# A change to a kernel

A Trainium2 kernel in raw Bass. Each change is traced through the code before it is run; then its result is given, and at the end why.

## The inputs

From the reference program:

~~~python
kernel_name = 'mk_adj_preln_d4_adj_r2_9004e2'
~~~

The reference program's inputs, by name, type and shape:

~~~text
x: float32 [16, 512, 128]
adj: float32 [16, 512, 512]
L0_gnn_W: float32 [128, 128]
L0_gnn_bias: float32 [128]
L0_gnn_prelu_a: float32 []
L1_gnn_gamma: float32 [128]
L1_gnn_beta: float32 [128]
L1_gnn_W_self: float32 [128, 128]
L1_gnn_W_neigh: float32 [128, 128]
L2_gnn_Wq: float32 [128, 128]
L2_gnn_Wk: float32 [128, 128]
L2_gnn_Wv: float32 [128, 128]
L2_gnn_Wo: float32 [128, 128]
L2_gnn_bo: float32 [128]
L3_gnn_w_se: float32 [3, 128]
L3_gnn_b_se: float32 [3]
L3_gnn_conv1_w: float32 [128, 128, 1]
L3_gnn_bn1_g: float32 [128]
L3_gnn_bn1_b: float32 [128]
L3_gnn_bn1_m: float32 [128]
L3_gnn_bn1_v: float32 [128]
L3_gnn_conv2_w: float32 [128, 128, 17]
L3_gnn_bn2_g: float32 [128]
L3_gnn_bn2_b: float32 [128]
L3_gnn_bn2_m: float32 [128]
L3_gnn_bn2_v: float32 [128]
L3_gnn_w_msg: float32 [128, 128]
L3_gnn_b_msg: float32 [128]
L3_gnn_w_ih: float32 [384, 256]
L3_gnn_b_ih: float32 [384]
L3_gnn_w_hh: float32 [384, 128]
L3_gnn_b_hh: float32 [384]
~~~

## The kernel

This version passes the check below. Parts that the changes do not touch are left out, as marked.

~~~python
from contextlib import ExitStack
import concourse.bass as bass
from concourse import mybir
F32 = mybir.dt.float32
BF16 = mybir.dt.bfloat16
ALU = mybir.AluOpType
ACT = mybir.ActivationFunctionType
AX = mybir.AxisListType
P = 128
B, N, D = 16, 512, 128
NT = N // P
HEADS, HD = 8, 16
HW = 32
TAPS = 17
PAD = TAPS // 2
EPS = 1e-5
ADJ_EPS = 1e-6
Q_PARTS = [0, 0, 1, 0, 2, 1]
K_PARTS = [0, 1, 0, 2, 0, 1]
SPLITS = len(Q_PARTS)
SCORE_ROWS = SPLITS * HD
MAX_ROWS = 3
NSE = 3
DIST_SQ = SPLITS * NSE
(GAMMA, BETA, PRELU, BN1G, BN1B, BN1M, BN1V, BN2G, BN2B, BN2M, BN2V, BIH, BHH) = (
    0, 1, 2, 3, 4, 5, 6, 7, 8, 9, 10, 11, 14)
NPAR = 17
SLOTS = 50
MAXES = 16
EXPS = 16
PROBS_LAG, USE_LAG = 1, 2
SLOT = dict(
    max0=3, turnM0=15, splitM0=16, max1=18, turnM1=30, splitM1=31, exp0=24, exp1=36,
    stats0=0, shift0=2, relu0=3, turn0=5, hT0=6, seq=7, colsum=7, seqcopy=8, agg=9, gcn=13, x1=14, degrs=16,
    shift1=16, relu1=17, stats2=19, turn2=22, xnT=23, uv=24, uscale=25, vcopy=26, lap=27, softin=31, soft=32,
    x2=34, shift3=36, relu3=37, turn3=39, hT3=40, qk=41, qkcopy=42, v=42, vcopy3=43, split=43,
    outT=1, norm=2, turnY=3, yT=4, proj=5, x3=6, shift4=8, relu4=9, turn4=10, hT4=11, conv1=12, conv1relu=13,
    emb=13, conv2=14, turnE=15, copyE=16, dist=17, near=18, nmp=22, nmpT=24, xconv=31, gru=33, gates=34,
    hidden=37, nin=38, new=40, back=42, x4=43,
)
def unit(slot, first):
    n = slot - first
    k = (2 * n + 2) // 3
    return k if 0 <= k < 8 and 3 * k // 2 == n else None
class Graph:
    def __init__(self, c, turn=None):
        self.c, self.turn = c, turn
        self.par = c % 2
    def __add__(self, k):
        return Graph(self.c + k, self.turn)
    def __sub__(self, k):
        return Graph(self.c - k, self.turn)
    def index(self):
        return self.c if self.turn is None else self.turn * 2 + self.c
    def count(self, per, k=0):
        first = per * self.c + k
        if self.turn is None:
            return max(first, 0)
        assert first > 0
        return self.turn * (2 * per) + first
    def loads(self, k=1):
        half = self.c // 2 + k
        if self.turn is None:
            return max(16 * half, 0)
        assert half > 0
        return self.turn * 16 + 16 * half
def wait(eng, sem, value):
    if isinstance(value, int) and value <= 0:
        return
    eng.wait_ge(sem, value)
def wait_alone(eng, sem, value, passed):
    if isinstance(value, int) and value <= 0:
        return
    eng.wait_ge(sem, value)
    eng.sem_inc(passed, 1)
def pipeline(eng, iteration):
    iteration(Graph(0), None, None)
    iteration(Graph(1), Graph(0), None)
    iteration(Graph(2), Graph(1), Graph(0))
    with eng.Fori(0, (B - 4) // 2) as turn:
        iteration(Graph(3, turn), Graph(2, turn), Graph(1, turn))
        iteration(Graph(4, turn), Graph(3, turn), Graph(2, turn))
    iteration(Graph(B - 1), Graph(B - 2), Graph(B - 3))
    iteration(None, Graph(B - 1), Graph(B - 2))
    iteration(None, None, Graph(B - 1))
def build(nc, x, adj_t, weights, rows, params, conv2, out):
    ctx = ExitStack()
    with ctx:
        def sb(name, shape, dt=F32):
            return ctx.enter_context(nc.sbuf_tensor(name, shape, dt))
        def ps(name, shape):
            return ctx.enter_context(nc.psum_tensor(name, shape, F32))
        def sem(name):
            return ctx.enter_context(nc.semaphore(name))
        wt = sb("wt", [P, 6, D])
        w_lap = sb("w_lap", [P, 2, D])
        w_self = sb("w_self", [P, D])
        w_emb = sb("w_emb", [P, D + NSE])
        w_gru = sb("w_gru", [P, 3, 3 * D])
        w_conv2 = sb("w_conv2", [P, TAPS, D])
        row = sb("row", [P, 3 * D + NSE])
        par = sb("par", [P, NPAR])
        bn_scale = sb("bn_scale", [P, 2])
        bn_shift = sb("bn_shift", [P, 2])
# ... lines 105 to 110 left out
        x_in = sb("x_in", [P, 2, NT, D])
        adj_T = sb("adj_T", [P, 2, NT, N])
        f_stat = sb("f_stat", [P, NT, 6])
        f_mom = sb("f_mom", [P, NT, 2])
        f_var = sb("f_var", [P, NT])
        f_rstd = sb("f_rstd", [P, NT])
        f_shift = sb("f_shift", [P, NT])
        f_h = sb("f_h", [P, NT, D])
        f_z = sb("f_z", [P, NT, D])
        f_hT = sb("f_hT", [P, N])
        seq = sb("seq", [P, NT, D + 1])
        gcn_pre = sb("gcn_pre", [P, NT, D])
        x1 = sb("x1", [P, NT, D])
# ... lines 124 to 129 left out
        v_lap = sb("v_lap", [P, NT, D])
        pre = sb("pre", [P, NT, D])
        soft = sb("soft", [P, NT, D])
        junk = sb("junk", [P, NT, N], BF16)
        x2 = sb("x2", [P, NT, D])
        x2b = sb("x2b", [P, 2, NT, D])
        qf = sb("qf", [P, N])
        kf = sb("kf", [P, N])
        q_part = sb("q_part", [P, 3, N], BF16)
        k_part = sb("k_part", [P, 3, N], BF16)
# ... lines 140 to 145 left out
        ex = sb("ex", [P, 3, 2, N])
        pr = sb("pr", [P, 3, 2, N])
        o_T = sb("o_T", [P, 2, N])
        r_sum = sb("r_sum", [P, 2, NT, 4])
        y = sb("y", [P, NT, D])
        y_T = sb("y_T", [P, N])
        x3 = sb("x3", [P, NT, D])
        t_stat = sb("t_stat", [P, NT, 6])
        t_mom = sb("t_mom", [P, NT, 2])
        t_var = sb("t_var", [P, NT])
        t_rstd = sb("t_rstd", [P, NT])
        t_shift = sb("t_shift", [P, NT])
        t_h = sb("t_h", [P, NT, D])
        t_hT = sb("t_hT", [P, N])
        conv_in = sb("conv_in", [P, N + 2 * PAD])
        emb = sb("emb", [P, NT, D + NSE])
        msg = sb("msg", [P, NT, D])
        s_rest = sb("s_rest", [P, 2, NT, NSE])
# ... lines 164 to 171 left out
        mask_T = sb("mask_T", [P, NT, N])
        near = sb("near", [P, NT, N])
        nmp_T = sb("nmp_T", [P, N])
        xconv_T = sb("xconv_T", [P, N])
        t_r = sb("t_r", [P, N])
        t_z = sb("t_z", [P, N])
        h_n = sb("h_n", [P, N])
        n_T = sb("n_T", [P, N])
        new_T = sb("new_T", [P, N])
        x4 = sb("x4", [P, NT, D])
        q_dram = nc.dram_tensor("q_dram", [2, 3, P, N], BF16).ap()
        k_dram = nc.dram_tensor("k_dram", [2, 3, P, N], BF16).ap()
        p_max = ps("p_max", [P, 2, N])
        p_exp = ps("p_exp", [P, 2, N])
        p_out = ps("p_out", [P, N])
        p_conv = ps("p_conv", [P, N])
        p_f = ps("p_f", [P, 2, N])
# ... lines 189 to 191 left out
        s_const = sem("constants_ready")
        s_bn = sem("bn_folded")
        s_bnv = sem("bn_var")
        s_x = [sem("x_loaded0"), sem("x_loaded1")]
        s_adj = [sem("adj_loaded0"), sem("adj_loaded1")]
        s_mask = sem("mask_loaded")
        s_fstat = sem("f_stats")
        s_fmom = sem("f_moments")
        s_fvar = sem("f_var_eps")
        s_frstd = sem("f_rstd")
        s_fshift = sem("f_shift")
        s_fh = sem("f_relu_h")
        s_fz = sem("f_scaled_z")
        s_fturn = sem("f_turned")
# ... lines 206 to 212 left out
        s_x1 = sem("x1_ready")
# ... lines 214 to 236 left out
        s_qs = sem("q_split")
        s_ks = sem("k_split")
        s_qd = sem("q_written")
        s_kd = sem("k_written")
# ... lines 241 to 266 left out
        s_thT = sem("t_hT_ready")
        s_c1 = sem("conv1_product")
        s_cin = sem("conv2_in")
        s_c2 = sem("conv2_product")
        s_embp = sem("embedding_product")
        s_emb = sem("embedding_biased")
        s_msg = sem("messages_ready")
# ... lines 274 to 286 left out
        s_gn = sem("gate_n_product")
# ... lines 288 to 298 left out
        s_passed_sp = sem("sp_waits_passed")
        s_passed_pool = sem("pool_waits_passed")
        s_passed_dve = sem("dve_waits_passed")
        s_out = [sem("stored0"), sem("stored1")]
        W0, WQ, WK, WV, WO, WC1 = range(6)
        N_WEIGHTS = 6 + 3 + 2 + 3 + 1 + 2
        N_CONST = 13
        def head_rows(t, group):
            return [group * 4 + (t % 2) * 2 + b for b in range(2)]
        block = ctx.enter_context(nc.Block())
        @block.sync
        def _(sp):
            for n, k in enumerate((0, 3, 4, 5, 6, 7)):
                sp.dma_start(wt[:, n, :], weights[k]).then_inc(s_weights, 16)
            sp.dma_start(w_self[:, :], weights[1]).then_inc(s_weights, 16)
            sp.dma_start(w_lap[:, 0, :], weights[2]).then_inc(s_weights, 16)
            sp.dma_start(w_emb[:, 0:D], weights[8]).then_inc(s_weights, 16)
            sp.dma_start(w_emb[:, D:D + NSE], rows[:, 3 * D + NSE:3 * D + 2 * NSE]).then_inc(s_weights, 16)
            sp.dma_start(row[:, :], rows[:, 0:3 * D + NSE]).then_inc(s_weights, 16)
            for k in range(3):
                sp.dma_start(w_gru[:, k, :].rearrange("p (a n) -> p a n", a=3),
                             weights[9 + 3 * k:12 + 3 * k].rearrange("a p n -> p a n")).then_inc(s_weights, 16)
            sp.dma_start(par[:, :], params).then_inc(s_weights, 16)
            sp.dma_start(w_conv2[:, 0:9, :], conv2[0:9].rearrange("k p n -> p k n")).then_inc(s_weights, 16)
            sp.dma_start(w_conv2[:, 9:TAPS, :], conv2[9:TAPS].rearrange("k p n -> p k n")).then_inc(s_weights, 16)
            def iteration(front, att, tail):
                if front:
                    wait_alone(sp, s_x1, (front - 2).count(1, 1), s_passed_sp)
                    sp.dma_start(x_in[:, front.par, :, :],
                                 x[front.index()].rearrange("(t p) d -> p t d", p=P)).then_inc(s_x[front.par], 16)
                    wait_alone(sp, s_pr, (front - 2).count(EXPS, EXPS), s_passed_sp)
                    sp.dma_start(adj_T[:, front.par, :, :],
                                 adj_t[front.index()].rearrange("(t p) n -> p t n", p=P)).then_inc(s_adj[front.par], 16)
                if tail:
                    wait_alone(sp, s_nm, tail.count(NT), s_passed_sp)
                    sp.dma_start(mask_T[:, :, :],
                                 adj_t[tail.index()].rearrange("(t p) n -> p t n", p=P)).then_inc(s_mask, 16)
                for group in range(2):
                    if att:
                        wait_alone(sp, s_mpart, att.count(10, 5 * (group + 1)), s_passed_sp)
                        for j in range(MAX_ROWS):
                            sp.dma_start(q_st[SCORE_ROWS + j:SCORE_ROWS + j + 1, att.par, 4 * group:4 * group + 4, :],
                                         max_part[:, group, j, :]).then_inc(s_mrow[group], 16)
                if front:
                    wait_alone(sp, s_qs, front.count(4, 4), s_passed_sp)
                    sp.dma_start(q_dram[front.par].rearrange("a p n -> p a n"), q_part[:, :, :]).then_inc(s_qd, 16)
                    wait_alone(sp, s_ks, front.count(4, 4), s_passed_sp)
                    sp.dma_start(k_dram[front.par].rearrange("a p n -> p a n"), k_part[:, :, :]).then_inc(s_kd, 16)
                    wait_alone(sp, s_ep, (front - 2).count(EXPS, EXPS), s_passed_sp)
                    wait_alone(sp, s_qd, front.count(16, 16), s_passed_sp)
                    for s, part in enumerate(Q_PARTS):
                        sp.dma_start(q_st[HD * s:HD * s + HD, front.par, :, :],
                                     q_dram[front.par, part].rearrange("(h d) n -> d h n", d=HD)
                                     ).then_inc(s_qst[front.par], 16)
                    wait_alone(sp, s_kd, front.count(16, 16), s_passed_sp)
                    for s, part in enumerate(K_PARTS):
                        sp.dma_start(k_st[HD * s:HD * s + HD, front.par, :, :],
                                     k_dram[front.par, part].rearrange("(h d) n -> d h n", d=HD)
                                     ).then_inc(s_kst[front.par], 16)
                if tail:
                    wait_alone(sp, s_x4, tail.count(1, 1), s_passed_sp)
                    sp.dma_start(out[tail.index()].rearrange("(t p) d -> p t d", p=P),
                                 x4[:, :, :]).then_inc(s_out[tail.par], 16)
            pipeline(sp, iteration)
            for parity in range(2):
                sp.wait_ge(s_out[parity], 16 * (B // 2))
        @block.gpsimd
        def _(pool):
# ... lines 367 to 378 left out
            pool.wait_ge(s_const, 8)
            pool.memset(k_st[SCORE_ROWS:P, :, :, :], 1.0).then_inc(s_const, 1)
            pool.wait_ge(s_const, 9)
            pool.memset(conv_in[:, :], 0.0).then_inc(s_const, 1)
            pool.memset(dl[:, :, :], 0.0).then_inc(s_const, 1)
            pool.memset(dr[:, :, :], 0.0).then_inc(s_const, 1)
            pool.wait_ge(s_const, 12)
            pool.memset(dr[:, :, DIST_SQ:DIST_SQ + 3], 0.0).then_inc(s_const, 1)
            pool.wait_ge(s_weights, 16 * N_WEIGHTS)
            pool.tensor_tensor(w_lap[:, 1, :], w_self[:, :], w_lap[:, 0, :], ALU.add).then_inc(s_bn, 1)
# ... lines 389 to 391 left out
            def inverse_root(var, mom, out_, s_mom, s_var, s_rstd, value):
                wait_alone(pool, s_mom, value, s_passed_pool)
                pool.tensor_scalar(var[:, :], mom[:, :, 1], EPS, None, ALU.add).then_inc(s_var, 1)
                pool.wait_ge(s_var, value)
                pool.tensor_tensor(out_[:, :], var[:, :], half_pow[:, 0:NT], ALU.pow).then_inc(s_rstd, 1)
            def iteration(front, att, tail):
                for slot in range(SLOTS):
                    if front:
                        for k, step in enumerate(("stats0", "x1", "stats2", "x2")):
                            if slot == SLOT[step]:
                                inverse_root(f_var, f_mom, f_rstd, s_fmom, s_fvar, s_frstd, front.count(4, k + 1))
                        if slot == SLOT["gcn"]:
                            pool.wait_ge(s_dfl, front.count(1, 1))
                            pool.tensor_tensor(deg_pow[:, :], deg_floor[:, :], half_pow[:, :], ALU.pow
                                               ).then_inc(s_dpow, 1)
                        if slot == SLOT["stats2"]:
                            pool.wait_ge(s_frstd, front.count(4, 3))
                            wait_alone(pool, s_fturn, front.count(3), s_passed_pool)
                            for t in range(NT):
                                last = pool.tensor_scalar(f_z[:, t, :], f_h[:, t, :], f_mom[:, t, 0:1],
                                                          f_rstd[:, t:t + 1], ALU.subtract, ALU.mult)
                            last.then_inc(s_fz, 1)
                        if slot == SLOT["x2"]:
                            pool.wait_ge(s_x2, front.count(1, 1))
                            wait(pool, s_x3, (front - 2).count(1, 1))
                            pool.tensor_tensor(x2b[:, front.par, :, :], x2[:, :, :],
                                               row[:, D:2 * D].unsqueeze(1).to_broadcast([P, NT, D]), ALU.add
                                               ).then_inc(s_x2b, 1)
                        if slot == SLOT["split"]:
                            pool.wait_ge(s_kf, front.count(1, 1))
                            wait_alone(pool, s_kd, front.count(16), s_passed_pool)
                            pool.tensor_scalar(k_part[:, 0, :], kf[:, :], 1.0, None, ALU.mult).then_inc(s_ks, 1)
                            pool.wait_ge(s_ks, front.count(4, 1))
                            pool.tensor_tensor(kf[:, :], kf[:, :], k_part[:, 0, :], ALU.subtract).then_inc(s_ks, 1)
                            wait_alone(pool, s_ks, front.count(4, 2), s_passed_pool)
                            pool.tensor_scalar(k_part[:, 1, :], kf[:, :], 1.0, None, ALU.mult).then_inc(s_ks, 1)
                            pool.wait_ge(s_ks, front.count(4, 3))
                            pool.tensor_tensor(k_part[:, 2, :], kf[:, :], k_part[:, 1, :], ALU.subtract
                                               ).then_inc(s_ks, 1)
                    if tail:
                        if slot == SLOT["x3"]:
                            inverse_root(t_var, t_mom, t_rstd, s_tmom, s_tvar, s_trstd, tail.count(1, 1))
                        if slot in (SLOT["near"], SLOT["near"] + 2):
                            pool.wait_ge(s_mask, tail.count(16, 16))
                            for t in range(slot - SLOT["near"], slot - SLOT["near"] + 2):
                                pool.wait_ge(s_near, tail.count(NT, t + 1))
                                pool.tensor_tensor(near[:, t, :], near[:, t, :], mask_T[:, t, :], ALU.mult
                                                   ).then_inc(s_nm, 1)
            pipeline(pool, iteration)
        @block.vector
        def _(dve):
# ... lines 443 to 449 left out
            dve.tensor_copy(gate_bias[:, 2:3], par[:, BHH + 2:BHH + 3]).then_inc(s_bnv, 1)
            dve.wait_ge(s_bnv, 6)
            dve.tensor_scalar(gate_bias[:, :], gate_bias[:, :], 0.5, None, ALU.mult).then_inc(s_bn, 1)
            dve.wait_ge(s_const, N_CONST)
            def norm_stats(src, stat, mom, s_stat, s_mom, value):
                for t in range(NT):
                    last = dve.bn_stats(stat[:, t, :], src[:, t, :])
                last.then_inc(s_stat, 1)
                wait_alone(dve, s_stat, value, s_passed_dve)
                for t in range(NT):
                    last = dve.bn_aggr(mom[:, t, :], stat[:, t, :])
                last.then_inc(s_mom, 1)
            def norm_shift(mom, rstd, shift, s_rstd, s_shift, value):
                dve.wait_ge(s_rstd, value)
                dve.scalar_tensor_tensor(out=shift[:, :], in0=mom[:, :, 0], scalar=-1.0, in1=rstd[:, :],
                                         op0=ALU.mult, op1=ALU.mult).then_inc(s_shift, 1)
            def take_max(att, k):
                h, half = k // 2, k % 2
                dve.wait_ge(s_mp, att.count(MAXES, k + 1))
                dve.tensor_reduce(maxes[:, h, 2 * half:2 * half + 2], p_max[:, :, :], AX.X, ALU.max).then_inc(s_mx, 1)
# ... lines 470 to 483 left out
            def probs(att, k):
                t = (k % 8) // 2
                dve.wait_ge(s_e, att.count(EXPS, k + 1))
                wait(dve, s_pv, att.count(EXPS, k + 1 - 3))
                r = k % 3
                dve.scalar_tensor_tensor(out=pr[:, r, :, :],
                                         in0=adj_T[:, att.par, t, :].unsqueeze(1).to_broadcast([P, 2, N]),
                                         scalar=ADJ_EPS, in1=ex[:, r, :, :], op0=ALU.add, op1=ALU.mult
                                         ).then_inc(s_pr, 1)
            def per_node(col):
                return col.unsqueeze(2).to_broadcast([P, NT, D])
            def iteration(front, att, tail):
                for slot in range(SLOTS):
                    if att:
                        for group in range(2):
# ... lines 499 to 503 left out
                            k = unit(slot - PROBS_LAG, SLOT[f"exp{group}"])
                            if k is not None:
                                probs(att, k + group * EXPS // 2)
                    if front:
                        if slot == SLOT["stats0"]:
                            dve.wait_ge(s_x[front.par], front.loads())
                            norm_stats(x_in[:, front.par], f_stat, f_mom, s_fstat, s_fmom, front.count(4, 1))
                        if slot == SLOT["shift0"]:
                            norm_shift(f_mom, f_rstd, f_shift, s_frstd, s_fshift, front.count(4, 1))
                        if slot == SLOT["seqcopy"]:
                            dve.wait_ge(s_seqp, front.count(1, 1))
                            dve.tensor_copy(seq[:, :, 0:D], p_f[:, 1, :].rearrange("p (t d) -> p t d", t=NT)
# ... lines 516 to 571 left out
                            norm_shift(f_mom, f_rstd, f_shift, s_frstd, s_fshift, front.count(4, 4))
                        if slot == SLOT["split"]:
                            dve.wait_ge(s_qf, front.count(1, 1))
                            wait(dve, s_qd, front.count(16))
                            dve.tensor_copy(q_part[:, 0, :], qf[:, :]).then_inc(s_qs, 1)
                            dve.wait_ge(s_qs, front.count(4, 1))
                            dve.tensor_tensor(qf[:, :], qf[:, :], q_part[:, 0, :], ALU.subtract).then_inc(s_qs, 1)
                            dve.wait_ge(s_qs, front.count(4, 2))
                            dve.tensor_copy(q_part[:, 1, :], qf[:, :]).then_inc(s_qs, 1)
                            dve.wait_ge(s_qs, front.count(4, 3))
                            dve.tensor_tensor(q_part[:, 2, :], qf[:, :], q_part[:, 1, :], ALU.subtract
                                              ).then_inc(s_qs, 1)
                    if tail:
# ... lines 585 to 597 left out
                        if slot == SLOT["x3"]:
                            dve.wait_ge(s_pj, tail.count(1, 1))
                            dve.wait_ge(s_x2b, tail.count(1, 1))
                            dve.tensor_tensor(x3[:, :, :], p_exp[:, 1, :].rearrange("p (t d) -> p t d", t=NT),
                                              x2b[:, tail.par, :, :], ALU.add).then_inc(s_x3, 1)
                            dve.wait_ge(s_x3, tail.count(1, 1))
                            norm_stats(x3, t_stat, t_mom, s_tstat, s_tmom, tail.count(1, 1))
                        if slot == SLOT["shift4"]:
                            norm_shift(t_mom, t_rstd, t_shift, s_trstd, s_tshift, tail.count(1, 1))
                        if slot == SLOT["emb"]:
                            dve.wait_ge(s_embp, tail.count(1, 1))
                            dve.tensor_tensor(emb[:, :, :], p_e4[:, :, 0:D + NSE],
                                              row[:, 2 * D:3 * D + NSE].unsqueeze(1).to_broadcast([P, NT, D + NSE]),
# ... lines 611 to 614 left out
                            def place(tile, parts, part, src, scale):
                                for n, q in enumerate(parts):
                                    if q == part:
                                        last = dve.tensor_scalar(tile[:, :, NSE * n:NSE * n + NSE], src, scale, None, ALU.mult)
                                return last
# ... lines 620 to 672 left out
                                                     op0=ALU.mult, op1=ALU.add).then_inc(s_new, 1)
                        if slot == SLOT["x4"]:
                            dve.wait_ge(s_nb, tail.count(1, 1))
                            wait(dve, s_out[(tail - 1).par], (tail - 1).loads())
                            dve.tensor_tensor(x4[:, :, :], p_conv[:, :].rearrange("p (t d) -> p t d", t=NT),
                                              x3[:, :, :], ALU.add).then_inc(s_x4, 1)
            pipeline(dve, iteration)
        @block.scalar
        def _(act):
            act.wait_ge(s_bn, 3)
            act.wait_ge(s_const, N_CONST)
            def relu_norm(dst, src, rstd, shift):
                for t in range(NT):
                    last = act.activation(dst[:, t, :], src[:, t, :], ACT.Relu, bias=shift[:, t:t + 1],
                                          scale=rstd[:, t:t + 1])
                return last
            def exps(att, k):
                act.wait_ge(s_ep, att.count(EXPS, k + 1))
                wait(act, s_pr, att.count(EXPS, k + 1 - 3))
                act.activation(ex[:, k % 3, :, :], p_exp[:, :, :], ACT.Exp).then_inc(s_e, 1)
            def iteration(front, att, tail):
                for slot in range(SLOTS):
                    if att:
                        for group in range(2):
# ... lines 697 to 700 left out
                                act.wait_ge(s_pv, att.count(EXPS, (group + 1) * EXPS // 2))
                                wait(act, s_on, att.count(1))
                                act.activation(o_T[:, group, :], p_out[:, :], ACT.Copy).then_inc(s_oT, 1)
                    if front:
                        if slot == SLOT["relu0"]:
                            act.wait_ge(s_fshift, front.count(3, 1))
                            relu_norm(f_h, x_in[:, front.par], f_rstd, f_shift).then_inc(s_fh, 1)
                        if slot == SLOT["hT0"]:
                            act.wait_ge(s_fturn, front.count(3, 1))
                            act.activation(f_hT[:, :], p_f[:, 0, :], ACT.Copy).then_inc(s_fhT, 1)
                        if slot == SLOT["colsum"]:
                            act.wait_ge(s_adj[front.par], front.loads())
                            for t in range(NT):
                                last = act.activation(junk[:, t, :], adj_T[:, front.par, t, :], ACT.Copy,
                                                      accum_out=deg[:, 0, t:t + 1])
                            last.then_inc(s_dout, 1)
                        if slot == SLOT["relu1"]:
# ... lines 718 to 738 left out
                            act.activation(f_hT[:, :], p_f[:, 0, :], ACT.Copy).then_inc(s_fhT, 1)
                        if slot == SLOT["qkcopy"]:
                            act.wait_ge(s_qp, front.count(1, 1))
                            wait(act, s_qs, front.count(4))
                            act.activation(qf[:, :], p_f[:, 1, :], ACT.Copy, scale=HD ** -0.5).then_inc(s_qf, 1)
                            act.wait_ge(s_kp, front.count(1, 1))
                            wait(act, s_ks, front.count(4))
                            act.activation(kf[:, :], p_f[:, 0, :], ACT.Copy).then_inc(s_kf, 1)
                        if slot == SLOT["vcopy3"]:
                            act.wait_ge(s_vp, front.count(1, 1))
# ... lines 749 to 752 left out
                    if tail:
# ... lines 754 to 761 left out
                            act.activation(t_hT[:, :], p_conv[:, :], ACT.Copy).then_inc(s_thT, 1)
                        if slot == SLOT["conv1relu"]:
                            act.wait_ge(s_c1, tail.count(1, 1))
                            act.activation(conv_in[:, PAD:PAD + N], p_conv[:, :], ACT.Relu, bias=bn_shift[:, 0:1],
                                           scale=bn_scale[:, 0:1]).then_inc(s_cin, 1)
                        for half in range(2):
                            if slot == SLOT["near"] + 2 * half:
# ... lines 769 to 791 left out
            pipeline(act, iteration)
        @block.tensor
        def _(pe):
            pe.wait_ge(s_bn, 3)
            pe.wait_ge(s_const, N_CONST)
            def turn(dst, src):
                for t in range(NT):
                    last = pe.transpose(dst[:, t * P:t * P + P], src(t), ident[:, :])
                return last
            def max_scores(att, k):
                h, half = k // 2, k % 2
                wait(pe, s_mx, att.count(MAXES, k))
                for b in range(2):
                    qb = 2 * half + b
                    last = pe.matmul(p_max[:, b, :], q_st[0:SCORE_ROWS, att.par, h, qb * P:qb * P + P],
                                     k_st[0:SCORE_ROWS, att.par, h, :], start=True, stop=True)
                last.then_inc(s_mp, 1)
# ... lines 809 to 824 left out
                    last = pe.matmul(p_out[HW * j:HW * j + HW, :], vals[:, att.par, t, h, :], pr[:, k % 3, b, :],
                                     start=(t == 0), stop=(t == NT - 1), skip_group_check=True)
                last.then_inc(s_pv, 1)
            def iteration(front, att, tail):
                for slot in range(SLOTS):
                    if att:
                        for group in range(2):
# ... lines 832 to 915 left out
                    if tail:
# ... lines 917 to 942 left out
                        k = slot - SLOT["conv2"]
                        if 0 <= k < TAPS:
                            if k == 0:
                                pe.wait_ge(s_cin, tail.count(1, 1))
                            mm = pe.matmul(p_conv[:, :], w_conv2[:, k, :], conv_in[:, k:k + N],
                                           start=(k == 0), stop=(k == TAPS - 1))
                            if k == TAPS - 1:
                                mm.then_inc(s_c2, 1)
                        if slot == SLOT["turnE"]:
# ... lines 952 to 974 left out
                        def gate(dst, cols, parts):
                            for n, (k, rhs) in enumerate(parts):
                                last = pe.matmul(dst, w_gru[:, k, cols * D:cols * D + D], rhs[:, :], start=(n == 0),
                                                 stop=(n == len(parts) - 1))
                            return last
# ... lines 980 to 997 left out
def kernel(**inputs):
# ... lines 999 to 1025 left out
    args = [nc.dram_tensor(k, v.shape, mybir.dt.from_np(v.dtype), kind="ExternalInput").ap()
            for k, v in arrays.items()]
    out = nc.dram_tensor("out", (B, N, D), F32, kind="ExternalOutput").ap()
# ... lines 1029 to 1032 left out
~~~

## The check

Each version is built for the chip and then run in the instruction-level simulator with its race detector on. The run must end, and the outputs must be finite and agree with the reference within bounds. A version can fail by a data race, a semaphore race, a deadlock, NaN or inf, wrong values, a read of memory that it has not written, or a refusal by the build. The simulator fills memory that was never written with NaN and refuses most reads of bytes that still belong to an earlier tile.

## Change 1, to the kernel above

~~~diff
--- before.py
+++ after.py
@@ -3,6 +3,7 @@
 from concourse import mybir
 F32 = mybir.dt.float32
 BF16 = mybir.dt.bfloat16
+F32R = mybir.dt.float32r
 ALU = mybir.AluOpType
 ACT = mybir.ActivationFunctionType
 AX = mybir.AxisListType
@@ -30,12 +31,13 @@
 EXPS = 16
 PROBS_LAG, USE_LAG = 1, 2
 SLOT = dict(
-    max0=3, turnM0=15, splitM0=16, max1=18, turnM1=30, splitM1=31, exp0=24, exp1=36,
-    stats0=0, shift0=2, relu0=3, turn0=5, hT0=6, seq=7, colsum=7, seqcopy=8, agg=9, gcn=13, x1=14, degrs=16,
-    shift1=16, relu1=17, stats2=19, turn2=22, xnT=23, uv=24, uscale=25, vcopy=26, lap=27, softin=31, soft=32,
-    x2=34, shift3=36, relu3=37, turn3=39, hT3=40, qk=41, qkcopy=42, v=42, vcopy3=43, split=43,
+    max0=1, turnM0=14, splitM0=15, max1=17, turnM1=29, splitM1=30, exp0=24, exp1=36,
+    stats0=42, shift0=44, relu0=45,
+    turn0=0, hT0=1, seq=2, colsum=2, seqcopy=3, agg=4, gcn=8, x1=9, degrs=11,
+    shift1=11, relu1=12, stats2=14, turn2=17, xnT=18, uv=19, uscale=20, vcopy=21, lap=22, softin=26, soft=27,
+    x2=29, shift3=31, relu3=32, turn3=34, hT3=35, qk=36, qkcopy=37, v=38, vcopy3=39, split=38,
     outT=1, norm=2, turnY=3, yT=4, proj=5, x3=6, shift4=8, relu4=9, turn4=10, hT4=11, conv1=12, conv1relu=13,
-    emb=13, conv2=14, turnE=15, copyE=16, dist=17, near=18, nmp=22, nmpT=24, xconv=31, gru=33, gates=34,
+    convsplit=13, emb=14, conv2=15, turnE=16, copyE=17, dist=18, near=19, nmp=22, nmpT=24, xconv=32, gru=33, gates=34,
     hidden=37, nin=38, new=40, back=42, x4=43,
 )
 def unit(slot, first):
@@ -74,15 +76,16 @@
     eng.wait_ge(sem, value)
     eng.sem_inc(passed, 1)
 def pipeline(eng, iteration):
-    iteration(Graph(0), None, None)
-    iteration(Graph(1), Graph(0), None)
-    iteration(Graph(2), Graph(1), Graph(0))
+    iteration(Graph(0), None, None, None)
+    iteration(Graph(1), Graph(0), None, None)
+    iteration(Graph(2), Graph(1), Graph(0), None)
+    iteration(Graph(3), Graph(2), Graph(1), Graph(0))
     with eng.Fori(0, (B - 4) // 2) as turn:
-        iteration(Graph(3, turn), Graph(2, turn), Graph(1, turn))
-        iteration(Graph(4, turn), Graph(3, turn), Graph(2, turn))
-    iteration(Graph(B - 1), Graph(B - 2), Graph(B - 3))
-    iteration(None, Graph(B - 1), Graph(B - 2))
-    iteration(None, None, Graph(B - 1))
+        iteration(Graph(4, turn), Graph(3, turn), Graph(2, turn), Graph(1, turn))
+        iteration(Graph(5, turn), Graph(4, turn), Graph(3, turn), Graph(2, turn))
+    iteration(None, Graph(B - 1), Graph(B - 2), Graph(B - 3))
+    iteration(None, None, Graph(B - 1), Graph(B - 2))
+    iteration(None, None, None, Graph(B - 1))
 def build(nc, x, adj_t, weights, rows, params, conv2, out):
     ctx = ExitStack()
     with ctx:
@@ -97,7 +100,8 @@
         w_self = sb("w_self", [P, D])
         w_emb = sb("w_emb", [P, D + NSE])
         w_gru = sb("w_gru", [P, 3, 3 * D])
-        w_conv2 = sb("w_conv2", [P, TAPS, D])
+        w_conv2h = sb("w_conv2h", [P, TAPS, D], F32R)
+        w_conv2l = sb("w_conv2l", [P, TAPS, D], F32R)
         row = sb("row", [P, 3 * D + NSE])
         par = sb("par", [P, NPAR])
         bn_scale = sb("bn_scale", [P, 2])
@@ -130,7 +134,8 @@
         v_lap = sb("v_lap", [P, NT, D])
         pre = sb("pre", [P, NT, D])
         soft = sb("soft", [P, NT, D])
-        junk = sb("junk", [P, NT, N], BF16)
+        junk = [tile[:, half:half + 2, :].rearrange("p t d -> p (t d)").bitcast(BF16)
+                for tile in (soft, pre) for half in (0, 2)]
         x2 = sb("x2", [P, NT, D])
         x2b = sb("x2b", [P, 2, NT, D])
         qf = sb("qf", [P, N])
@@ -148,16 +153,16 @@
         o_T = sb("o_T", [P, 2, N])
         r_sum = sb("r_sum", [P, 2, NT, 4])
         y = sb("y", [P, NT, D])
-        y_T = sb("y_T", [P, N])
         x3 = sb("x3", [P, NT, D])
         t_stat = sb("t_stat", [P, NT, 6])
         t_mom = sb("t_mom", [P, NT, 2])
         t_var = sb("t_var", [P, NT])
         t_rstd = sb("t_rstd", [P, NT])
         t_shift = sb("t_shift", [P, NT])
-        t_h = sb("t_h", [P, NT, D])
+        t_h = y
         t_hT = sb("t_hT", [P, N])
-        conv_in = sb("conv_in", [P, N + 2 * PAD])
+        conv_h = sb("conv_h", [P, N + 2 * PAD], F32R)
+        conv_l = sb("conv_l", [P, N + 2 * PAD], F32R)
         emb = sb("emb", [P, NT, D + NSE])
         msg = sb("msg", [P, NT, D])
         s_rest = sb("s_rest", [P, 2, NT, NSE])
@@ -172,13 +177,14 @@
         mask_T = sb("mask_T", [P, NT, N])
         near = sb("near", [P, NT, N])
         nmp_T = sb("nmp_T", [P, N])
+        y_T = nmp_T
         xconv_T = sb("xconv_T", [P, N])
         t_r = sb("t_r", [P, N])
         t_z = sb("t_z", [P, N])
         h_n = sb("h_n", [P, N])
         n_T = sb("n_T", [P, N])
         new_T = sb("new_T", [P, N])
-        x4 = sb("x4", [P, NT, D])
+        w_conv2 = ex[:, :, :, :].rearrange("p a b n -> p (a b n)")[:, 0:TAPS * D].rearrange("p (k n) -> p k n", n=D)
         q_dram = nc.dram_tensor("q_dram", [2, 3, P, N], BF16).ap()
         k_dram = nc.dram_tensor("k_dram", [2, 3, P, N], BF16).ap()
         p_max = ps("p_max", [P, 2, N])
@@ -267,6 +273,8 @@
         s_thT = sem("t_hT_ready")
         s_c1 = sem("conv1_product")
         s_cin = sem("conv2_in")
+        s_ch = sem("conv2_in_high")
+        s_cl = sem("conv2_in_low")
         s_c2 = sem("conv2_product")
         s_embp = sem("embedding_product")
         s_emb = sem("embedding_biased")
@@ -302,7 +310,7 @@
         s_out = [sem("stored0"), sem("stored1")]
         W0, WQ, WK, WV, WO, WC1 = range(6)
         N_WEIGHTS = 6 + 3 + 2 + 3 + 1 + 2
-        N_CONST = 13
+        N_CONST = 14
         def head_rows(t, group):
             return [group * 4 + (t % 2) * 2 + b for b in range(2)]
         block = ctx.enter_context(nc.Block())
@@ -321,11 +329,12 @@
             sp.dma_start(par[:, :], params).then_inc(s_weights, 16)
             sp.dma_start(w_conv2[:, 0:9, :], conv2[0:9].rearrange("k p n -> p k n")).then_inc(s_weights, 16)
             sp.dma_start(w_conv2[:, 9:TAPS, :], conv2[9:TAPS].rearrange("k p n -> p k n")).then_inc(s_weights, 16)
-            def iteration(front, att, tail):
+            def iteration(head, front, att, tail):
+                if head:
+                    wait_alone(sp, s_x1, (head - 2).count(1, 1), s_passed_sp)
+                    sp.dma_start(x_in[:, head.par, :, :],
+                                 x[head.index()].rearrange("(t p) d -> p t d", p=P)).then_inc(s_x[head.par], 16)
                 if front:
-                    wait_alone(sp, s_x1, (front - 2).count(1, 1), s_passed_sp)
-                    sp.dma_start(x_in[:, front.par, :, :],
-                                 x[front.index()].rearrange("(t p) d -> p t d", p=P)).then_inc(s_x[front.par], 16)
                     wait_alone(sp, s_pr, (front - 2).count(EXPS, EXPS), s_passed_sp)
                     sp.dma_start(adj_T[:, front.par, :, :],
                                  adj_t[front.index()].rearrange("(t p) n -> p t n", p=P)).then_inc(s_adj[front.par], 16)
@@ -340,9 +349,9 @@
                             sp.dma_start(q_st[SCORE_ROWS + j:SCORE_ROWS + j + 1, att.par, 4 * group:4 * group + 4, :],
                                          max_part[:, group, j, :]).then_inc(s_mrow[group], 16)
                 if front:
-                    wait_alone(sp, s_qs, front.count(4, 4), s_passed_sp)
+                    wait_alone(sp, s_qs, front.count(3, 3), s_passed_sp)
                     sp.dma_start(q_dram[front.par].rearrange("a p n -> p a n"), q_part[:, :, :]).then_inc(s_qd, 16)
-                    wait_alone(sp, s_ks, front.count(4, 4), s_passed_sp)
+                    wait_alone(sp, s_ks, front.count(3, 3), s_passed_sp)
                     sp.dma_start(k_dram[front.par].rearrange("a p n -> p a n"), k_part[:, :, :]).then_inc(s_kd, 16)
                     wait_alone(sp, s_ep, (front - 2).count(EXPS, EXPS), s_passed_sp)
                     wait_alone(sp, s_qd, front.count(16, 16), s_passed_sp)
@@ -358,7 +367,7 @@
                 if tail:
                     wait_alone(sp, s_x4, tail.count(1, 1), s_passed_sp)
                     sp.dma_start(out[tail.index()].rearrange("(t p) d -> p t d", p=P),
-                                 x4[:, :, :]).then_inc(s_out[tail.par], 16)
+                                 x3[:, :, :]).then_inc(s_out[tail.par], 16)
             pipeline(sp, iteration)
             for parity in range(2):
                 sp.wait_ge(s_out[parity], 16 * (B // 2))
@@ -379,10 +388,11 @@
             pool.wait_ge(s_const, 8)
             pool.memset(k_st[SCORE_ROWS:P, :, :, :], 1.0).then_inc(s_const, 1)
             pool.wait_ge(s_const, 9)
-            pool.memset(conv_in[:, :], 0.0).then_inc(s_const, 1)
+            pool.memset(conv_h[:, :].bitcast(F32), 0.0).then_inc(s_const, 1)
+            pool.memset(conv_l[:, :].bitcast(F32), 0.0).then_inc(s_const, 1)
             pool.memset(dl[:, :, :], 0.0).then_inc(s_const, 1)
             pool.memset(dr[:, :, :], 0.0).then_inc(s_const, 1)
-            pool.wait_ge(s_const, 12)
+            pool.wait_ge(s_const, 13)
             pool.memset(dr[:, :, DIST_SQ:DIST_SQ + 3], 0.0).then_inc(s_const, 1)
             pool.wait_ge(s_weights, 16 * N_WEIGHTS)
             pool.tensor_tensor(w_lap[:, 1, :], w_self[:, :], w_lap[:, 0, :], ALU.add).then_inc(s_bn, 1)
@@ -394,12 +404,14 @@
                 pool.tensor_scalar(var[:, :], mom[:, :, 1], EPS, None, ALU.add).then_inc(s_var, 1)
                 pool.wait_ge(s_var, value)
                 pool.tensor_tensor(out_[:, :], var[:, :], half_pow[:, 0:NT], ALU.pow).then_inc(s_rstd, 1)
-            def iteration(front, att, tail):
+            def iteration(head, front, att, tail):
                 for slot in range(SLOTS):
+                    if head and slot == SLOT["stats0"]:
+                        inverse_root(f_var, f_mom, f_rstd, s_fmom, s_fvar, s_frstd, head.count(4, 1))
                     if front:
-                        for k, step in enumerate(("stats0", "x1", "stats2", "x2")):
+                        for k, step in enumerate(("x1", "stats2", "x2")):
                             if slot == SLOT[step]:
-                                inverse_root(f_var, f_mom, f_rstd, s_fmom, s_fvar, s_frstd, front.count(4, k + 1))
+                                inverse_root(f_var, f_mom, f_rstd, s_fmom, s_fvar, s_frstd, front.count(4, k + 2))
                         if slot == SLOT["gcn"]:
                             pool.wait_ge(s_dfl, front.count(1, 1))
                             pool.tensor_tensor(deg_pow[:, :], deg_floor[:, :], half_pow[:, :], ALU.pow
@@ -419,13 +431,10 @@
                                                ).then_inc(s_x2b, 1)
                         if slot == SLOT["split"]:
                             pool.wait_ge(s_kf, front.count(1, 1))
-                            wait_alone(pool, s_kd, front.count(16), s_passed_pool)
-                            pool.tensor_scalar(k_part[:, 0, :], kf[:, :], 1.0, None, ALU.mult).then_inc(s_ks, 1)
-                            pool.wait_ge(s_ks, front.count(4, 1))
                             pool.tensor_tensor(kf[:, :], kf[:, :], k_part[:, 0, :], ALU.subtract).then_inc(s_ks, 1)
-                            wait_alone(pool, s_ks, front.count(4, 2), s_passed_pool)
+                            wait_alone(pool, s_ks, front.count(3, 1), s_passed_pool)
                             pool.tensor_scalar(k_part[:, 1, :], kf[:, :], 1.0, None, ALU.mult).then_inc(s_ks, 1)
-                            pool.wait_ge(s_ks, front.count(4, 3))
+                            pool.wait_ge(s_ks, front.count(3, 2))
                             pool.tensor_tensor(k_part[:, 2, :], kf[:, :], k_part[:, 1, :], ALU.subtract
                                                ).then_inc(s_ks, 1)
                     if tail:
@@ -450,6 +459,9 @@
             dve.tensor_copy(gate_bias[:, 2:3], par[:, BHH + 2:BHH + 3]).then_inc(s_bnv, 1)
             dve.wait_ge(s_bnv, 6)
             dve.tensor_scalar(gate_bias[:, :], gate_bias[:, :], 0.5, None, ALU.mult).then_inc(s_bn, 1)
+            dve.tensor_copy(w_conv2h[:, :, :], w_conv2).then_inc(s_bnv, 1)
+            dve.wait_ge(s_bnv, 7)
+            dve.tensor_tensor(w_conv2l[:, :, :], w_conv2, w_conv2h[:, :, :].bitcast(F32), ALU.subtract).then_inc(s_bn, 1)
             dve.wait_ge(s_const, N_CONST)
             def norm_stats(src, stat, mom, s_stat, s_mom, value):
                 for t in range(NT):
@@ -492,7 +504,7 @@
                                          ).then_inc(s_pr, 1)
             def per_node(col):
                 return col.unsqueeze(2).to_broadcast([P, NT, D])
-            def iteration(front, att, tail):
+            def iteration(head, front, att, tail):
                 for slot in range(SLOTS):
                     if att:
                         for group in range(2):
@@ -504,12 +516,13 @@
                             k = unit(slot - PROBS_LAG, SLOT[f"exp{group}"])
                             if k is not None:
                                 probs(att, k + group * EXPS // 2)
+                    if head:
+                        if slot == SLOT["stats0"]:
+                            dve.wait_ge(s_x[head.par], head.loads())
+                            norm_stats(x_in[:, head.par], f_stat, f_mom, s_fstat, s_fmom, head.count(4, 1))
+                        if slot == SLOT["shift0"]:
+                            norm_shift(f_mom, f_rstd, f_shift, s_frstd, s_fshift, head.count(4, 1))
                     if front:
-                        if slot == SLOT["stats0"]:
-                            dve.wait_ge(s_x[front.par], front.loads())
-                            norm_stats(x_in[:, front.par], f_stat, f_mom, s_fstat, s_fmom, front.count(4, 1))
-                        if slot == SLOT["shift0"]:
-                            norm_shift(f_mom, f_rstd, f_shift, s_frstd, s_fshift, front.count(4, 1))
                         if slot == SLOT["seqcopy"]:
                             dve.wait_ge(s_seqp, front.count(1, 1))
                             dve.tensor_copy(seq[:, :, 0:D], p_f[:, 1, :].rearrange("p (t d) -> p t d", t=NT)
@@ -572,13 +585,10 @@
                             norm_shift(f_mom, f_rstd, f_shift, s_frstd, s_fshift, front.count(4, 4))
                         if slot == SLOT["split"]:
                             dve.wait_ge(s_qf, front.count(1, 1))
-                            wait(dve, s_qd, front.count(16))
-                            dve.tensor_copy(q_part[:, 0, :], qf[:, :]).then_inc(s_qs, 1)
-                            dve.wait_ge(s_qs, front.count(4, 1))
                             dve.tensor_tensor(qf[:, :], qf[:, :], q_part[:, 0, :], ALU.subtract).then_inc(s_qs, 1)
-                            dve.wait_ge(s_qs, front.count(4, 2))
+                            dve.wait_ge(s_qs, front.count(3, 1))
                             dve.tensor_copy(q_part[:, 1, :], qf[:, :]).then_inc(s_qs, 1)
-                            dve.wait_ge(s_qs, front.count(4, 3))
+                            dve.wait_ge(s_qs, front.count(3, 2))
                             dve.tensor_tensor(q_part[:, 2, :], qf[:, :], q_part[:, 1, :], ALU.subtract
                                               ).then_inc(s_qs, 1)
                     if tail:
@@ -598,12 +608,19 @@
                         if slot == SLOT["x3"]:
                             dve.wait_ge(s_pj, tail.count(1, 1))
                             dve.wait_ge(s_x2b, tail.count(1, 1))
+                            wait(dve, s_out[(tail - 1).par], (tail - 1).loads())
                             dve.tensor_tensor(x3[:, :, :], p_exp[:, 1, :].rearrange("p (t d) -> p t d", t=NT),
                                               x2b[:, tail.par, :, :], ALU.add).then_inc(s_x3, 1)
                             dve.wait_ge(s_x3, tail.count(1, 1))
                             norm_stats(x3, t_stat, t_mom, s_tstat, s_tmom, tail.count(1, 1))
                         if slot == SLOT["shift4"]:
                             norm_shift(t_mom, t_rstd, t_shift, s_trstd, s_tshift, tail.count(1, 1))
+                        if slot == SLOT["convsplit"]:
+                            dve.wait_ge(s_cin, tail.count(1, 1))
+                            dve.tensor_copy(conv_h[:, PAD:PAD + N], xconv_T[:, :]).then_inc(s_ch, 1)
+                            dve.wait_ge(s_ch, tail.count(1, 1))
+                            dve.tensor_tensor(conv_l[:, PAD:PAD + N], xconv_T[:, :],
+                                              conv_h[:, PAD:PAD + N].bitcast(F32), ALU.subtract).then_inc(s_cl, 1)
                         if slot == SLOT["emb"]:
                             dve.wait_ge(s_embp, tail.count(1, 1))
                             dve.tensor_tensor(emb[:, :, :], p_e4[:, :, 0:D + NSE],
@@ -673,13 +690,12 @@
                                                      op0=ALU.mult, op1=ALU.add).then_inc(s_new, 1)
                         if slot == SLOT["x4"]:
                             dve.wait_ge(s_nb, tail.count(1, 1))
-                            wait(dve, s_out[(tail - 1).par], (tail - 1).loads())
-                            dve.tensor_tensor(x4[:, :, :], p_conv[:, :].rearrange("p (t d) -> p t d", t=NT),
+                            dve.tensor_tensor(x3[:, :, :], p_conv[:, :].rearrange("p (t d) -> p t d", t=NT),
                                               x3[:, :, :], ALU.add).then_inc(s_x4, 1)
             pipeline(dve, iteration)
         @block.scalar
         def _(act):
-            act.wait_ge(s_bn, 3)
+            act.wait_ge(s_bn, 4)
             act.wait_ge(s_const, N_CONST)
             def relu_norm(dst, src, rstd, shift):
                 for t in range(NT):
@@ -690,7 +706,7 @@
                 act.wait_ge(s_ep, att.count(EXPS, k + 1))
                 wait(act, s_pr, att.count(EXPS, k + 1 - 3))
                 act.activation(ex[:, k % 3, :, :], p_exp[:, :, :], ACT.Exp).then_inc(s_e, 1)
-            def iteration(front, att, tail):
+            def iteration(head, front, att, tail):
                 for slot in range(SLOTS):
                     if att:
                         for group in range(2):
@@ -701,17 +717,18 @@
                                 act.wait_ge(s_pv, att.count(EXPS, (group + 1) * EXPS // 2))
                                 wait(act, s_on, att.count(1))
                                 act.activation(o_T[:, group, :], p_out[:, :], ACT.Copy).then_inc(s_oT, 1)
+                    if head and slot == SLOT["relu0"]:
+                        act.wait_ge(s_fshift, head.count(3, 1))
+                        wait(act, s_fturn, head.count(3))
+                        relu_norm(f_h, x_in[:, head.par], f_rstd, f_shift).then_inc(s_fh, 1)
                     if front:
-                        if slot == SLOT["relu0"]:
-                            act.wait_ge(s_fshift, front.count(3, 1))
-                            relu_norm(f_h, x_in[:, front.par], f_rstd, f_shift).then_inc(s_fh, 1)
                         if slot == SLOT["hT0"]:
                             act.wait_ge(s_fturn, front.count(3, 1))
                             act.activation(f_hT[:, :], p_f[:, 0, :], ACT.Copy).then_inc(s_fhT, 1)
                         if slot == SLOT["colsum"]:
                             act.wait_ge(s_adj[front.par], front.loads())
                             for t in range(NT):
-                                last = act.activation(junk[:, t, :], adj_T[:, front.par, t, :], ACT.Copy,
+                                last = act.activation(junk[t], adj_T[:, front.par, t, :], ACT.Copy,
                                                       accum_out=deg[:, 0, t:t + 1])
                             last.then_inc(s_dout, 1)
                         if slot == SLOT["relu1"]:
@@ -739,10 +756,12 @@
                             act.activation(f_hT[:, :], p_f[:, 0, :], ACT.Copy).then_inc(s_fhT, 1)
                         if slot == SLOT["qkcopy"]:
                             act.wait_ge(s_qp, front.count(1, 1))
-                            wait(act, s_qs, front.count(4))
+                            wait(act, s_qd, front.count(16))
+                            act.activation(q_part[:, 0, :], p_f[:, 1, :], ACT.Copy, scale=HD ** -0.5)
                             act.activation(qf[:, :], p_f[:, 1, :], ACT.Copy, scale=HD ** -0.5).then_inc(s_qf, 1)
                             act.wait_ge(s_kp, front.count(1, 1))
-                            wait(act, s_ks, front.count(4))
+                            wait(act, s_kd, front.count(16))
+                            act.activation(k_part[:, 0, :], p_f[:, 0, :], ACT.Copy)
                             act.activation(kf[:, :], p_f[:, 0, :], ACT.Copy).then_inc(s_kf, 1)
                         if slot == SLOT["vcopy3"]:
                             act.wait_ge(s_vp, front.count(1, 1))
@@ -762,7 +781,8 @@
                             act.activation(t_hT[:, :], p_conv[:, :], ACT.Copy).then_inc(s_thT, 1)
                         if slot == SLOT["conv1relu"]:
                             act.wait_ge(s_c1, tail.count(1, 1))
-                            act.activation(conv_in[:, PAD:PAD + N], p_conv[:, :], ACT.Relu, bias=bn_shift[:, 0:1],
+                            wait(act, s_gn, tail.count(1))
+                            act.activation(xconv_T[:, :], p_conv[:, :], ACT.Relu, bias=bn_shift[:, 0:1],
                                            scale=bn_scale[:, 0:1]).then_inc(s_cin, 1)
                         for half in range(2):
                             if slot == SLOT["near"] + 2 * half:
@@ -792,7 +812,7 @@
             pipeline(act, iteration)
         @block.tensor
         def _(pe):
-            pe.wait_ge(s_bn, 3)
+            pe.wait_ge(s_bn, 4)
             pe.wait_ge(s_const, N_CONST)
             def turn(dst, src):
                 for t in range(NT):
@@ -825,7 +845,7 @@
                     last = pe.matmul(p_out[HW * j:HW * j + HW, :], vals[:, att.par, t, h, :], pr[:, k % 3, b, :],
                                      start=(t == 0), stop=(t == NT - 1), skip_group_check=True)
                 last.then_inc(s_pv, 1)
-            def iteration(front, att, tail):
+            def iteration(head, front, att, tail):
                 for slot in range(SLOTS):
                     if att:
                         for group in range(2):
@@ -943,9 +963,11 @@
                         k = slot - SLOT["conv2"]
                         if 0 <= k < TAPS:
                             if k == 0:
-                                pe.wait_ge(s_cin, tail.count(1, 1))
-                            mm = pe.matmul(p_conv[:, :], w_conv2[:, k, :], conv_in[:, k:k + N],
-                                           start=(k == 0), stop=(k == TAPS - 1))
+                                pe.wait_ge(s_cl, tail.count(1, 1))
+                            pe.matmul(p_conv[:, :], w_conv2h[:, k, :], conv_h[:, k:k + N], start=(k == 0), stop=False)
+                            pe.matmul(p_conv[:, :], w_conv2l[:, k, :], conv_h[:, k:k + N], start=False, stop=False)
+                            mm = pe.matmul(p_conv[:, :], w_conv2h[:, k, :], conv_l[:, k:k + N], start=False,
+                                           stop=(k == TAPS - 1))
                             if k == TAPS - 1:
                                 mm.then_inc(s_c2, 1)
                         if slot == SLOT["turnE"]:
~~~

### Trace

1. Hunks in order.
- `F32R` is added.
- `SLOT` is re-timed. The stats0/shift0/relu0 steps move to 42/44/45, other front steps move earlier, and `convsplit=13` is new.
- `pipeline` gains a fourth role, `head`.
- `w_conv2` becomes `w_conv2h`/`w_conv2l` (F32R), with a staging view in `ex`.
- `junk` becomes bf16 views of `soft` and `pre`. `t_h` is `y`, `y_T` is `nmp_T`, `x4` is gone, and `conv_in` becomes `conv_h`/`conv_l`.
- `s_ch` and `s_cl` are added, `N_CONST` is 14, and `s_bn` waits go from 3 to 4.
- SP: `x_in` is loaded for head, q/k splits count 3, and the store reads `x3`.
- Pool: two memsets replace one, the first inverse root belongs to head, and the k split is shorter.
- DVE: weight split, head norm, shorter q split, `s_out` wait at x3, `convsplit`, and x4 written into `x3`.
- ACT: relu0 for head, direct writes of `q_part[:, 0]` and `k_part[:, 0]`, and `xconv_T` as conv1 output.
- PE: three f32r matmuls per tap.

2. Pipeline trips. The prologue heads are 0, 1, 2, 3. `Fori(0, 6)` runs heads 4+2t and 5+2t, so turn 0 gives 4, 5 and turn 5 gives 14, 15. The last body has front 14, att 13, tail 12. The epilogue runs fronts 15, then att 15, then tail 15. Every graph meets each role once. Inside the loop front is c=4,3, att 3,2 and tail 2,1, so `assert first > 0` holds on the printed counts. `(tail - 1).loads()` at c=1 has half 0+1=1, giving 16+16·turn. This is correct for parity 0.

3. Head on shared front state. Can the `stats0` steps at slot 42 overwrite `f_mom` or `f_rstd` in use by graph c-1? The DVE passed `s_frstd` at 4(c-1)+4 in shift3 (31), so Pool's fourth read of `f_mom` is over. ACT relu3 (32) reads `f_rstd` and `f_shift`. The DVE waits `s_qf` at slot 38, which ACT increments at 37, after relu3 in its FIFO. Pool's `f_rstd` write waits `s_fmom`, which follows on the DVE. Closed.

4. `f_h` at slot 45: `wait(act, s_fturn, head.count(3))` is 3c, all three turns of graph c-1 (0 for c=0, 12 for c=4). The following front uses counts 4c+2 to 4c+4 through `k + 2`, leaving no gap after head's 4c+1. All printed front steps of the previous graph lie at or before slot 39, so increment order is kept. `p_f` is next written at turn0, slot 0. That turn needs `f_h` from ACT, which already copied q, k and v at slots 37 and 39.

5. `x_in`. SP loads head i after `s_x1` reaches (i-2)+1. Graph i-2 is front in iteration i-1, x1 slot 9. For head 4 the wait is 3, reached in iteration 3. No cycle arises: this load is first in SP's body and is consumed at slot 42.

6. q/k split. Are the removed waits replaced? ACT waits `s_qd` at 16c before `q_part[:, 0, :]`. That DMA was issued after `s_qs` 3c, so it covers the old DMA read and the DVE reads of `qf`. The new write carries no increment, but the next ACT activation increments `s_qf`. ACT is strict FIFO with engine-attached completion, so the DVE read of part 0 follows. Parts 1 and 2 are written after `s_qf`, which carries ACT's `s_qd` wait. Counts per graph are 3: subtract 3c+1, copy 3c+2, subtract 3c+3, and SP waits 3c+3. The k side matches with `s_kd`, `s_kf` and `s_ks`. The scale and fp32 source are the same for both ACT outputs, so part 0 is the rounded `qf`.

7. Constants. The k_st memset brings `s_const` to 9. Then conv_h 10, conv_l 11, dl 12, dr 13, `wait_ge(s_const, 13)`, final 14. `N_CONST = 14` agrees.

8. Weight staging in `ex`: 17·128=2176 floats fit in 3072. The view is loaded under `s_weights`, whose full count is 16·17. The DVE wait before it reads `par` and the staging is among left-out lines. `s_bnv` goes 6→7 by the copy, then `w_conv2h` is read back as F32 after `wait_ge(s_bnv, 7)`. The subtract makes the fourth `s_bn` increment, taking the earlier total as the 3 awaited before. ACT waits for 4 before any `exps` write into `ex`, and PE waits for 4 before using the weights. Closed on printed lines.

9. `junk` aliasing: each view is 256 fp32, which is 512 bf16, matching N. ACT writes it at slot 2. Could the DVE still use `soft`/`pre` of graph c-1? ACT passed `s_fshift` 3c+1 at slot 45 of the preceding iteration, incremented by the DVE well past x2 at 29. The next fill of these tiles is in left-out lines. Deg results are consumed before that by the gcn step, slot 8.

10. `y`/`t_h`: PE's turnY and proj precede `s_pj`; the DVE then makes `s_tshift`, on which relu4 depends. `y_T`/`nmp_T`: uses lie at slots 4–5 and from 24 on. The next ACT write waits for a new turnY product, after last graph's gates on PE. The exact line is left out.

11. `x3` as output. At x3 (slot 6) the DVE waits for the previous store, so the DMA read is over before overwrite. Tail 0 gives 0, tail 1 gives 16 on parity 0, tail 15 waits graph 14: half 8, or 128. SP issued that store after `s_x4` in the prior iteration, so no cycle. Final `x3 = p_conv + x3` is element for element, and SP reads only after `s_x4`.

12. Conv split. ACT writes `xconv_T` after `s_gn` ≥ c. Other old readers are ordered too, since ACT passed this tail's norm shift, which the DVE issued after the last graph's new and x4. The DVE waits `s_cin` c+1, writes `conv_h`, waits `s_ch` c+1, and writes `conv_l` with `s_cl`. PE waits `s_cl` c+1. The old taps precede conv1 on PE, and conv1 precedes `s_cin`, so overwriting `conv_h` is ordered. The later `xconv_T` write follows conv2's product.

13. Does the accumulation stay right? Only the first of 51 matmuls has `start=True`, and only the last has stop. Output is one bank, 512 fp32. Columns k to k+511, with k=16 last, end at 527 of 528; pads are zero in both tiles. High·high + low·high + high·low drops only low·low. Pads are memset through an F32 bitcast; whether the builder wants an F32R producer, the Trainium skill does not say. Both operands are F32R, and starts are 4-byte aligned.

14. Space: +8704 −4096 −2048 −2048 +2112 −2048 = +576 bytes per partition. The growth is small and the full total cannot be formed.

15. Slot moves: conv2 runs 15–31, xconv 32, gates 34; near 19 and 21, nmp 22. ACT's q copy at 37 follows qk at 36, and the DVE split at 38 follows it. SP's max rows precede its q work, and exp0 at 24 follows splitM0 at 15. No printed cycle appears.

16. Forecast: nothing printed fails. The riskiest new access is head's rewrite of `f_h`, `f_rstd` and `f_shift` under the previous front. It is closed by `wait(act, s_fturn, head.count(3))` and by the DVE's `s_qf` wait. Residual risk lies in builder rules for F32R and in left-out readers of the aliased tiles. A pass is expected.

Verdict before the run: it passes the check (chance of passing: 77 in 100).

### Result

The version passed the check.

## Why change 1 passed

A near version deadlocked:

~~~text
DeadlockException: Deadlock detected!
simulate(): machine quiescent with 26 timeline(s) still parked — deadlock:
  core 0 I-2232: parked on SemWait { wait: SyncWait { sync_type: semaphore, id: 156, ant_name: Some("max_scores"), wait_mode: sem_ge_imm, wait_value: Some(209), wait_reg: None }, receive_overhead_ns: 7 }
  core 0 I-350: parked on SemWait { wait: SyncWait { sync_type: semaphore, id: 124, ant_name: Some("x1_ready"), wait_mode: sem_ge_imm, wait_value: Some(14), wait_reg: None }, receive_overhead_ns: 0 }
[cut]
~~~

From that version to this one:

~~~diff
--- before.py
+++ after.py
@@ -81,8 +81,7 @@
     iteration(Graph(2), Graph(1), Graph(0), None)
     iteration(Graph(3), Graph(2), Graph(1), Graph(0))
-    with eng.Fori(0, (B - 4) // 2 - 1) as turn:
+    with eng.Fori(0, (B - 4) // 2) as turn:
         iteration(Graph(4, turn), Graph(3, turn), Graph(2, turn), Graph(1, turn))
         iteration(Graph(5, turn), Graph(4, turn), Graph(3, turn), Graph(2, turn))
-    iteration(Graph(B - 1), Graph(B - 2), Graph(B - 3), Graph(B - 4))
     iteration(None, Graph(B - 1), Graph(B - 2), Graph(B - 3))
     iteration(None, None, Graph(B - 1), Graph(B - 2))
~~~

The place where this most easily breaks is the trip count of the four-role pipeline. The waits in `Graph.count` are absolute, so every graph must pass through each role, in order. The prologue gives head 0 to 3. `with eng.Fori(0, (B - 4) // 2) as turn:` makes 6 turns, heads 4 to 15, and its last body has front 14, att 13, tail 12. The next line, `iteration(None, Graph(B - 1), Graph(B - 2), Graph(B - 3))`, continues at front 15, att 14, tail 13.

The near version made 5 turns, ending at head 13, front 12, att 11, tail 10. It then ran head 15, front 14, att 13, tail 12, so head 14, front 13, att 12 and tail 11 never ran there.

Its message fits. For att 13, `take_max` waits for `max_scores` at 13·16+1 = 209, while att 0 to 11 supply 192. PE's `wait(pe, s_mx, att.count(MAXES, k))` would ask 208 of 192, so PE likely parks there or earlier; the cut text does not show it. For head 15, SP's `(head - 2).count(1, 1)` is 14 on `x1_ready`, while fronts 0 to 12 give 13.

The rule, that a wait needs that many increments, comes from the code; the message confirms it. The head's early rewrite of `f_h` is separately held by `wait(act, s_fturn, head.count(3))`.

The trace in hindsight. The forecast was right. Step 2 decided it: it ran the heads through turn 5 and matched the last body to the epilogue, which is exactly what the near version got wrong. Steps 8, 9, 10 and 12 rested partly on left-out lines: the wait before the weight split, the fills of `soft` and `pre`, the uses of `nmp_T`, and the later write of `xconv_T`. Step 14 could not form the full space total. The result settles, for the build and the simulator, the doubt in step 13 about the memset through a `bitcast(F32)`, the fit in step 14, and the left-out readers. It does not settle the left-out readers for a chip, which was not run.

To carry over. When a software pipeline with absolute semaphore counts gains a stage, list the graph number of each role in the last prologue body, the first and last loop bodies and the first epilogue body, and check that none is skipped or repeated.
